# Rebalance of the first attention pass: norm split between ScalarE and VectorE, mask bank, load order, and TensorE/GpSimd/VectorE issue order

A Trainium2 kernel in raw Bass, reviewed for correctness before it was run.

## The reference

~~~python
import numpy as np
import jax
import jax.numpy as jnp
def _softmax(x, axis=-1):
    return jax.nn.softmax(x, axis=axis)
def _gelu(x):
    return jax.nn.gelu(x, approximate=True)
def _silu(x):
    return jax.nn.silu(x)
def _sigmoid(x):
    return jax.nn.sigmoid(x)
def _layernorm(x, axis=-1, eps=1e-05):
    m = jnp.mean(x, axis=axis, keepdims=True)
    v = jnp.var(x, axis=axis, keepdims=True)
    return (x - m) / jnp.sqrt(v + eps)
def _scatter_add(tgt, idx, src, axis=0):
    return tgt.at[idx].add(src)
def _segment_sum(src, seg, n):
    return jax.ops.segment_sum(src, seg, n)
kernel_name = 'mk_adaln_d1_jaxref_r8_2db6c0'
def setup_inputs(seed: int=0):
    np.random.seed(seed)
    _w = jnp.asarray
    def _L0_attn_setup():
        import jax, jax.numpy as jnp
        import numpy as np
        BH = 32
        BW = 32
        key = jax.random.key(seed)
        k1, k2, k3, k4 = jax.random.split(key, 4)
        B, S, K, N = (2, 256, 512, 512)
        data = jax.random.normal(k1, (B, S, K), dtype=jnp.float32)
        weight = jax.random.normal(k2, (N, K), dtype=jnp.float32) * 0.02
        bias = jax.random.normal(k3, (N,), dtype=jnp.float32) * 0.02
        Nb, Kb = (N // BH, K // BW)
        block_on = jax.random.uniform(k4, (Nb, Kb)) < 0.3
        mask = jnp.repeat(jnp.repeat(block_on, BH, axis=0), BW, axis=1).astype(jnp.int32)
        return {'data': data, 'mask': mask, 'weight': weight, 'bias': bias}
    _L0_attn_in = _L0_attn_setup()
    def _L0_ffn_setup():
        import jax, jax.numpy as jnp
        import numpy as np
        DIM = 512
        HID = 1376
        R = 16
        SCALING = 32.0 / 16.0
        def _lora_linear(x, w, a, b):
            base = jnp.einsum('bsd,od->bso', x, w)
            low = jnp.einsum('bsr,or->bso', jnp.einsum('bsd,rd->bsr', x, a), b)
            return base + low * SCALING
        key = jax.random.key(seed)
        ks = jax.random.split(key, 10)
        s_in = 1.0 / np.sqrt(DIM)
        s_hid = 1.0 / np.sqrt(HID)
        return {'x': jax.random.normal(ks[0], (4, 256, DIM), jnp.float32), 'w1': jax.random.normal(ks[1], (HID, DIM), jnp.float32) * s_in, 'w3': jax.random.normal(ks[2], (HID, DIM), jnp.float32) * s_in, 'w2': jax.random.normal(ks[3], (DIM, HID), jnp.float32) * s_hid, 'lora_A1': jax.random.normal(ks[4], (R, DIM), jnp.float32) * s_in, 'lora_B1': jax.random.normal(ks[5], (HID, R), jnp.float32) * 0.02, 'lora_A3': jax.random.normal(ks[6], (R, DIM), jnp.float32) * s_in, 'lora_B3': jax.random.normal(ks[7], (HID, R), jnp.float32) * 0.02, 'lora_A2': jax.random.normal(ks[8], (R, HID), jnp.float32) * s_hid, 'lora_B2': jax.random.normal(ks[9], (DIM, R), jnp.float32) * 0.02}
    _L0_ffn_in = _L0_ffn_setup()
    _L0_c = _w((lambda *s: np.random.randn(*s).astype(np.float32) * 0.05)(2, 512))
    _L0_wmod = _w((lambda *s: np.random.randn(*s).astype(np.float32) * 0.05)(512, 6 * 512) * 512 ** (-0.5))
    _d = {'L0_attn_data': _L0_attn_in['data'], 'L0_attn_mask': _L0_attn_in['mask'], 'L0_attn_weight': _L0_attn_in['weight'], 'L0_attn_bias': _L0_attn_in['bias'], 'L0_ffn_w1': _L0_ffn_in['w1'], 'L0_ffn_w3': _L0_ffn_in['w3'], 'L0_ffn_w2': _L0_ffn_in['w2'], 'L0_ffn_lora_A1': _L0_ffn_in['lora_A1'], 'L0_ffn_lora_B1': _L0_ffn_in['lora_B1'], 'L0_ffn_lora_A3': _L0_ffn_in['lora_A3'], 'L0_ffn_lora_B3': _L0_ffn_in['lora_B3'], 'L0_ffn_lora_A2': _L0_ffn_in['lora_A2'], 'L0_ffn_lora_B2': _L0_ffn_in['lora_B2'], 'L0_c': _L0_c, 'L0_wmod': _L0_wmod}
    _x0 = _d['L0_attn_data']
    _d['L0_attn_data'] = jax.random.normal(jax.random.fold_in(jax.random.key(seed), 1), (2, 512, 512), dtype=_x0.dtype)
    del _x0
    return _d
def reference(L0_attn_data, L0_attn_mask, L0_attn_weight, L0_attn_bias, L0_ffn_w1, L0_ffn_w3, L0_ffn_w2, L0_ffn_lora_A1, L0_ffn_lora_B1, L0_ffn_lora_A3, L0_ffn_lora_B3, L0_ffn_lora_A2, L0_ffn_lora_B2, L0_c, L0_wmod):
    def _L0_attn_ref(data, mask, weight, bias):
        import jax, jax.numpy as jnp
        import numpy as np
        BH = 32
        BW = 32
        N, K = weight.shape
        Nb, Kb = (N // BH, K // BW)
        bm = mask.reshape(Nb, BH, Kb, BW).sum(axis=(1, 3)) > 0
        wb = weight.reshape(Nb, BH, Kb, BW) * bm[:, None, :, None].astype(weight.dtype)
        w = wb.reshape(N, K)
        out = jnp.einsum('bsk,nk->bsn', data, w) + bias
        return out
    def _L0_ffn_ref(x, w1, w3, w2, lora_A1, lora_B1, lora_A3, lora_B3, lora_A2, lora_B2):
        import jax, jax.numpy as jnp
        import numpy as np
        DIM = 512
        HID = 1376
        R = 16
        SCALING = 32.0 / 16.0
        def _lora_linear(x, w, a, b):
            base = jnp.einsum('bsd,od->bso', x, w)
            low = jnp.einsum('bsr,or->bso', jnp.einsum('bsd,rd->bsr', x, a), b)
            return base + low * SCALING
        h1 = _lora_linear(x, w1, lora_A1, lora_B1)
        h3 = _lora_linear(x, w3, lora_A3, lora_B3)
        g = jax.nn.silu(h1) * h3
        return _lora_linear(g, w2, lora_A2, lora_B2)
    x = L0_attn_data
    mod = (_silu(L0_c) @ L0_wmod).reshape(L0_c.shape[0], 6, 1, -1)
    sa, ca, ga, sb, cb, gb = (mod[:, 0], mod[:, 1], mod[:, 2], mod[:, 3], mod[:, 4], mod[:, 5])
    ga = (2 * (ga >= 0) - 1) * jnp.maximum(jnp.abs(ga), 0.25)
    gb = (2 * (gb >= 0) - 1) * jnp.maximum(jnp.abs(gb), 0.25)
    h = _layernorm(x, axis=-1) * (1 + ca) + sa
    x = x + ga * _L0_attn_ref(h, L0_attn_mask, L0_attn_weight, L0_attn_bias)
    h = _layernorm(x, axis=-1) * (1 + cb) + sb
    x = x + gb * _L0_ffn_ref(h, L0_ffn_w1, L0_ffn_w3, L0_ffn_w2, L0_ffn_lora_A1, L0_ffn_lora_B1, L0_ffn_lora_A3, L0_ffn_lora_B3, L0_ffn_lora_A2, L0_ffn_lora_B2)
    return x
_drawn_inputs = setup_inputs
def setup_inputs(seed=0):
    import zlib
    import numpy as np
    out = dict(_drawn_inputs(seed))
    spreads = {}
    factors = {'L0_attn_bias': 8.0}
    for name, (base, spread) in spreads.items():
        noise = np.random.default_rng([zlib.crc32(name.encode()), seed]).standard_normal(out[name].shape)
        drawn = base * np.exp(spread * noise) if base else spread * noise
        out[name] = jnp.asarray(drawn.astype(out[name].dtype))
    for name, factor in factors.items():
        out[name] = (out[name] * factor).astype(out[name].dtype)
    return out
~~~

## The kernel before

This version passed the check below.

Parts that the change does not touch are left out, as marked.

~~~python
from contextlib import ExitStack
import numpy as np
import concourse.bass as bass
from concourse import mybir
P = 128
ALU = mybir.AluOpType
ACT = mybir.ActivationFunctionType
AX = mybir.AxisListType
F32 = mybir.dt.float32
F32R = mybir.dt.float32r
I32 = mybir.dt.int32
B, S, D, HID, R = 2, 512, 512, 1376, 16
BLOCK = 32
SCALING = 32.0 / 16.0
EPS = 1e-05
GATE_MIN = 0.25
KT = D // P
T = S // P
TILES = B * T
NORMS = 2 * TILES
HT = -(-HID // P)
WIDTH = [min(P, HID - j * P) for j in range(HT)]
NB = D // BLOCK
HALF = D // 2
SLOTS = 4
EARLY_TILES = 2
WARM_MATMULS = 28
RANKS = 4 * R
QUAD = 32
SHIFT_A, SCALE_A, GATE_A, SHIFT_F, SCALE_F, GATE_F = range(6)
A2_COLS = -(-HT // 2) * P
LORA_B2, LORA_B13 = 0, 2 * D
LORA_A13 = LORA_B13 + HID
LORA_A2 = LORA_A13 + D
LORA_COLS = LORA_A2 + A2_COLS
LORA_FIRST, LORA_EARLY = 2, 4
LORA_CUTS = [(LORA_B13, LORA_B13 + 3 * P), (LORA_A13, LORA_A2), (LORA_A2, LORA_A2 + P), (LORA_B2, LORA_B13),
             (LORA_B13 + 3 * P, LORA_A13), (LORA_A2 + P, LORA_COLS)]
LORA_A = (1, 2, 5)
BLOCK_ONES, KEEP_B, KEEP_A = 0, P, P + 1
HALF_ON = P + 2
KEEP_BIAS = P + 4
IDENT = P + 6
MOD_C = IDENT + P
CONST_COLS = MOD_C + B * KT
PASSES = [(0, 0), (1, 0), (0, 1), (1, 1)]
CHUNKS = 12
LOW_DVE = (8, 9, 10, 11)
WHOLE_DVE = (4, 5, 6, 7, 9, 11)
X1_POOL = (4, 5, 6, 7)
TURN_BANKS = (1, 0, 2, 3)
GATE_COPIES = T
CENTRED = {0: 2, 1: 2, 4: 4, 5: 4, 6: 6, 8: 8, 9: 8, 10: 10}
NORMS_ACT = (2, 5, 8)
NORMS_DVE = (2, 3, 4)
X2_POOL = (0, 1, 2)
STEP_TURN = {3: 0, 4: 1, 5: 2, 6: 3}
MERGES = [("merge", r) for r in range(3 * HT)]
FIRST_MERGES = 2
FILL_H = 2
def side_jobs():
    jobs = [MERGES[2]]
    for s in range(HT):
        jobs += MERGES[3 * (s + 1):3 * (s + 2)]
        if s in STEP_TURN:
            jobs.append(("turn", STEP_TURN[s]))
    return jobs
SIDE_JOBS = side_jobs()
SIDE = {job: n for n, job in enumerate(SIDE_JOBS)}
def build(nc, x, mask, weight, bias, ffn, lora, wmod, consts, out):
    x_rows = x.rearrange("(b p t) d -> b p t d", b=B, p=P)
    out_rows = out.rearrange("b (p t) d -> b p t d", p=P)
    wmod_rows = wmod.rearrange("(k p) n -> p k n", p=P)
    with ExitStack() as ctx:
        def sb(name, shape, dt=F32, at=ctx):
            return at.enter_context(nc.sbuf_tensor(name, shape, dt))
        def sem(name):
            return ctx.enter_context(nc.semaphore(name))
# ... lines 79 to 130 left out
        acc = [ctx.enter_context(nc.psum_tensor(f"acc{t}", [P, D], F32)) for t in range(T)]
        up_a = ctx.enter_context(nc.psum_tensor("up_a", [P, S], F32))
        up_b = ctx.enter_context(nc.psum_tensor("up_b", [P, S], F32))
        side = [ctx.enter_context(nc.psum_tensor(f"side{n}", [P, 512], F32)) for n in range(2)]
# ... lines 135 to 208 left out
        x2_by_dve = sem("x2_by_dve")
        stored = sem("stored")
        def f32(ap):
            return ap.bitcast(F32)
        def weight_parts(r):
            j, n = divmod(r, 3)
            if n < 2:
                half = slice(n * KT // 2, (n + 1) * KT // 2)
                src = raw[:, r % SLOTS, 0:KT * WIDTH[j]].rearrange("p (k m n) -> p k m n", k=KT // 2, m=2)
                return src, up_hi[j][:, half], up_lo[j][:, half]
            return raw[0:WIDTH[j], r % SLOTS], down_hi[j][0:WIDTH[j]], down_lo[j][0:WIDTH[j]]
        def lora_place(n):
            lo, hi = LORA_CUTS[n]
            return lora_raw[:, lo:hi]
        front = [up_a, up_b, *side]
        def turn_bank(q):
            i, k = divmod(q, KT)
            return (acc[k], acc[TURN_BANKS[k]], (up_a, up_b, *side)[k])[i]
        def attn_bank(b, t):
            return acc[t] if b else front[t]
        def mask_bank(k):
            return acc[0] if k >= 2 else side[0]
        def mod_out_at(second, f):
            if second:
                return up_a[:, f * P:(f + 1) * P]
            return acc[0][:, 2 * P:3 * P] if f else up_b[:, 0:P]
        def cols_at(second, f):
            if second:
                return up_a[:, HALF + f * P:HALF + (f + 1) * P]
            return acc[0][:, 3 * P:4 * P] if f else up_a[:, 0:P]
        def mods_done(q):
            i, k = divmod(q, KT)
            return 3 if PASSES[i][1] else 1 + k // 2
        def merge_bank(r):
            return side[r] if r < FIRST_MERGES else side[SIDE[("merge", r)] % 2]
        def whole_place(q):
            return {2 * KT - 2: g, 2 * KT - 1: gate_row}[q][:] if q in (2 * KT - 2, 2 * KT - 1) else hbuf[:, q % 2]
        def low_done(q):
            by_dve = sum(n in LOW_DVE for n in range(q + 1))
            return (low_by_dve, by_dve) if q in LOW_DVE else (low_by_pool, q + 1 - by_dve)
        def h_done(q):
            by_dve = sum(n in WHOLE_DVE for n in range(q + 1))
            return (h_by_dve, by_dve) if q in WHOLE_DVE else (h_ready, q + 1 - by_dve)
        def x1_done(n):
            by_pool = sum(m in X1_POOL for m in range(n + 1))
            return (x1_by_pool, by_pool) if n in X1_POOL else (x1_by_dve, n + 1 - by_pool)
        def x2_done(n):
            by_pool = sum(m in X2_POOL for m in range(n + 1))
            return (x2_by_pool, by_pool) if n in X2_POOL else (x2_by_dve, n + 1 - by_pool)
        def gate_rows_out(n):
            return (acc[0][:, P:2 * P], front[1][:, 0:P])[n]
        block = ctx.enter_context(nc.Block())
        @block.sync
        def _(sp):
            def load_x(b):
                for t in range(T):
                    sp.dma_start(xt[:, b, t], x_rows[b, :, t]).then_inc(x_loaded[b][t], 16)
            def load_attention(k):
                sp.dma_start(mask_sb[:, k], mask[:, k]).then_inc(mask_loaded[k], 16)
                sp.dma_start(wa[:, k], weight[:, k]).then_inc(wa_loaded[k], 16)
            def load_lora(n):
                lo, hi = LORA_CUTS[n]
                sp.dma_start(lora_place(n), lora[:, lo:hi]).then_inc(lora_loaded[n], 16)
            def load_mod(lo, hi, loaded):
                sp.dma_start(wmod_sb[:, :, lo * D:hi * D], wmod_rows[:, :, lo * D:hi * D]).then_inc(loaded, 16)
            def load_first_mod(f):
                at = slice(f * D, (f + 1) * D)
                sp.dma_start(wmod_sb[:, :, at], wmod_rows[:, :, at]).then_inc(wmod_a_loaded[f], 16)
            load_x(0)
            sp.dma_start(mask_sb[:, 0], mask[:, 0]).then_inc(mask_loaded[0], 16)
            load_first_mod(0)
            sp.dma_start(wa[:, 0], weight[:, 0]).then_inc(wa_loaded[0], 16)
            load_attention(1)
            load_first_mod(1)
            load_attention(2)
            load_attention(3)
            load_mod(GATE_A, SHIFT_F, wmod_ga_loaded)
            load_x(1)
            for n in range(LORA_FIRST):
                load_lora(n)
            load_mod(SHIFT_F, GATE_F, wmod_f_loaded)
            for r in range(3 * HT):
                if r == 2:
                    load_mod(GATE_F, GATE_F + 1, wmod_gf_loaded)
                    for n in range(LORA_FIRST, len(LORA_CUTS)):
                        load_lora(n)
                if r >= SLOTS:
                    sp.wait_ge(w_ready, r - SLOTS + 1)
                sp.dma_start(raw[:, r % SLOTS], ffn[r]).then_inc(raw_loaded[r % SLOTS], 16)
            sp.wait_ge(gates_ready, 2)
            sp.wait_ge(*low_done(2 * KT - 1))
            sp.wait_ge(*low_done(CHUNKS + T - 1))
            for b in reversed(range(B)):
                for q in range(KT):
                    row = q * QUAD + b
                    sp.dma_start(gate_row_f[b][:, q * P:(q + 1) * P],
                                 gates_f[row:row + 1].unsqueeze(1).broadcast_to([1, P, P])
                                 ).then_inc(gate_row_loaded[b], 16)
            for n in range(TILES):
# ... lines 308 to 311 left out
        def _(pool):
# ... lines 313 to 315 left out
            nc.gpsimd.memset(f32(ones[:]), 1.0).then_inc(ones_ready, 1)
            def root(n, count):
                pool.wait_ge(moments_ready, n + count)
                at = slice(n, n + count)
                nc.gpsimd.tensor_scalar(rstd[:, at], moments[:, at, 1], EPS, None, ALU.add
                                        ).then_inc(variance_ready, count)
                pool.wait_ge(variance_ready, n + count)
                nc.gpsimd.tensor_tensor(rstd[:, at], rstd[:, at], exponent[:, 0:count], ALU.pow
                                        ).then_inc(rstd_ready, count)
            def low(q):
                i, k = divmod(q, KT)
                b, _ = PASSES[i]
                pool.wait_ge(high_ready, q + 1)
                if q < CHUNKS:
                    pool.wait_ge(*h_done(q))
                    src, tile = whole_place(q), (slice(None), k)
                else:
# ... lines 333 to 336 left out
            def spread(j):
                w = WIDTH[j]
                pool.wait_ge(parts_ready, 1 if j < 3 else len(LORA_CUTS))
                pool.wait_ge(half_on_ready, 1)
                if j:
                    pool.wait_ge(merge_out, 3 * (j - 1) + 2)
                for n in range(2):
                    nc.gpsimd.tensor_scalar(b13[:, n, 0:w],
                                            f32(parts[:, LORA_B13 + j * P:LORA_B13 + j * P + w]),
                                            half_on[:, n:n + 1], None, ALU.mult).then_inc(b13_ready, 1)
            def add_x1(n):
                b, t = divmod(n, T)
                pool.wait_ge(attn_gated, n + 1)
                nc.gpsimd.tensor_tensor(xt[:, b, t], mid[n % T], xt[:, b, t], ALU.add).then_inc(x1_by_pool, 1)
            def add_x2(n):
                b, t = divmod(n, T)
                pool.wait_ge(down_gated, n + 1)
                nc.gpsimd.tensor_tensor(xt[:, b, t], raw[:, t], xt[:, b, t], ALU.add).then_inc(x2_by_pool, 1)
            def gate_weight(j):
                w = WIDTH[j]
                dst = gated_sum[j % 2][0:w]
                pool.wait_ge(gate_row_loaded[1], 16 * KT)
                pool.wait_ge(w_ready, 3 * j + 3)
                if j >= 2:
                    pool.wait_ge(gated_low_ready, j - 1)
                nc.gpsimd.tensor_tensor(dst, f32(down_hi[j][0:w]), f32(down_lo[j][0:w]), ALU.add
                                        ).then_inc(down_summed, 1)
                pool.wait_ge(down_summed, j + 1)
                nc.gpsimd.tensor_tensor(dst, dst, gate_row_f[1][0:w], ALU.mult).then_inc(down_weight_gated, 1)
            def gated_low(j):
                w = WIDTH[j]
                pool.wait_ge(gated_high_ready, j + 1)
                nc.gpsimd.tensor_tensor(down_lo[j][0:w], gated_sum[j % 2][0:w], f32(down_hi[j][0:w]), ALU.subtract
                                        ).then_inc(gated_low_ready, 1)
            def masked_weight_low(k):
                pool.wait_ge(wa_high_ready, k + 1)
                nc.gpsimd.tensor_tensor(wa_lo[k][:], wa[:, k], f32(wa_hi[k][:]), ALU.subtract).then_inc(wa_ready, 1)
            pool.wait_ge(ones_ready, 1)
            pool.wait_ge(exponent_ready, 1)
            root(0, 2)
            root(2, 2)
            pool.wait_ge(rstd_ready, 4)
            masked_weight_low(0)
            low(0)
            masked_weight_low(1)
            low(1)
            masked_weight_low(2)
            low(2)
            root(T, 2)
            masked_weight_low(3)
            root(T + 2, 2)
            low(3)
            spread(0)
            low(KT)
            low(KT + 1)
            low(KT + 2)
            low(KT + 3)
            root(2 * T, 2)
            root(2 * T + 2, 2)
            spread(1)
            for n in range(T, TILES):
                add_x1(n)
            spread(2)
            spread(3)
            root(3 * T, 2)
            root(3 * T + 2, 2)
            spread(4)
            spread(5)
            low(12)
            spread(6)
            low(13)
            spread(7)
            low(14)
            spread(8)
            low(15)
            spread(9)
            spread(10)
# ... lines 414 to 423 left out
        def _(act):
# ... lines 425 to 439 left out
            def mod_evacuate():
                act.wait_ge(mod_out, 3)
                nc.scalar.activation(mod_rows[:, 1], up_a[:, 0:HALF], ACT.Copy).then_inc(mod_rows_ready, 1)
            def norm(n):
                i, t = divmod(n, T)
                act.wait_ge(centre_ready, CENTRED[n])
                if i:
                    act.wait_ge(turned, KT * i)
# ... lines 448 to 463 left out
            def whole(q):
# ... lines 465 to 468 left out
                nc.scalar.activation(whole_place(q), turn_bank(q)[:], ACT.Identity, bias=bias_col, scale=scale
                                     ).then_inc(h_ready, 1)
            def modulate_tile(t):
                b, second = PASSES[3]
# ... lines 473 to 475 left out
                for k in range(KT):
                    last = nc.scalar.activation(
                        work[:, t, k * P:(k + 1) * P], src[:, k * P:(k + 1) * P], ACT.Identity,
                        bias=shift[:, second, k, b:b + 1], scale=one_plus[:, second, k, b:b + 1])
                last.then_inc(h_ready, 1)
                act.wait_ge(*h_done(CHUNKS + t))
                act.wait_ge(attn_out, TILES)
                nc.scalar.activation(ht_hi[b][:, :, t * P:(t + 1) * P], work[:, t].rearrange("p (k s) -> p k s", k=KT),
# ... lines 484 to 493 left out
            def gate_size(n):
                act.wait_ge(gate_out, n + 1)
                if n:
                    act.wait_ge(gates_ready, 1)
                nc.scalar.activation(gate_abs[:], gate_rows_out(n), ACT.Abs, scale=2.0
                                     ).then_inc(gate_abs_ready, 1)
# ... lines 500 to 503 left out
            def masked_weight_high(k):
                act.wait_ge(wa_masked, k + 1)
                nc.scalar.activation(wa_hi[k][:], wa[:, k], ACT.Copy).then_inc(wa_high_ready, 1)
            bias_high()
            norm(0)
            norm(1)
            first_mod_evacuate(0)
            masked_weight_high(0)
            high(0)
            whole(0)
            masked_weight_high(1)
            high(1)
            whole(1)
            first_mod_evacuate(1)
            masked_weight_high(2)
            high(2)
            whole(2)
            masked_weight_high(3)
            high(3)
            whole(3)
            norm(T)
            gate_size(0)
            norm(T + 1)
            norm(T + 2)
            lora_high(0)
            high(4)
            high(5)
            high(6)
            high(7)
            for n in range(1, len(LORA_CUTS)):
                lora_high(n)
            mod_evacuate()
            norm(2 * T)
            norm(2 * T + 1)
            gate_size(1)
            norm(2 * T + 2)
            weight_high(0)
            weight_high(1)
            high(8)
            high(9)
            whole(8)
            high(10)
            high(11)
            whole(10)
            weight_high(2)
# ... lines 549 to 569 left out
        def _(dve):
            nc.vector.memset(f32(ht_lo[1][:, 0]), 1.0).then_inc(warm_ready, 1)
            def moment(n):
                i, t = divmod(n, T)
                b, second = PASSES[i]
# ... lines 575 to 582 left out
                nc.vector.bn_aggr(moments[:, n], stats[:, n % 2]).then_inc(moments_ready, 1)
            def norm(n):
                i, t = divmod(n, T)
                b, _ = PASSES[i]
# ... lines 587 to 589 left out
                nc.vector.tensor_scalar(work[:, t], xt[:, b, t], moments[:, n, 0:1], rstd[:, n:n + 1],
                                        ALU.subtract, ALU.mult).then_inc(normed, 1)
            def centres(n):
                dve.wait_ge(rstd_ready, n + 2)
                at = slice(n, n + 2)
                nc.vector.scalar_tensor_tensor(centre[:, at], moments[:, at, 0], -1.0, rstd[:, at],
                                               ALU.mult, ALU.mult).then_inc(centre_ready, 2)
            def low(q):
                i, k = divmod(q, KT)
                b, _ = PASSES[i]
                dve.wait_ge(high_ready, q + 1)
                dve.wait_ge(*h_done(q))
                nc.vector.tensor_tensor(ht_lo[b][:, k], whole_place(q), f32(ht_hi[b][:, k]), ALU.subtract
                                        ).then_inc(low_by_dve, 1)
            def whole(q):
# ... lines 605 to 610 left out
                nc.vector.tensor_scalar(whole_place(q), turn_bank(q)[:], one_plus[:, second, k, b:b + 1],
                                        shift[:, second, k, b:b + 1], ALU.mult, ALU.add).then_inc(h_by_dve, 1)
            def first_columns(f):
                dve.wait_ge(cols_out, 1 + f)
                src = cols_at(0, f).rearrange("p (v c b) -> p v c b", v=2, c=2)
# ... lines 616 to 630 left out
            def mask_on(k):
                blocks = slice(k * NB, (k + 1) * NB)
                dve.wait_ge(mask_out, k + 1)
                nc.vector.tensor_scalar(block_on[:, blocks], mask_bank(k)[:, blocks], 0.0, None, ALU.is_gt
                                        ).then_inc(block_on_ready, 1)
            def mask_weight(k):
                blocks = slice(k * NB, (k + 1) * NB)
                dve.wait_ge(block_on_ready, k + 1)
# ... lines 639 to 642 left out
            def gates_of(n):
# ... lines 644 to 648 left out
                nc.vector.scalar_tensor_tensor(dst[:], gate_abs[:], 2 * GATE_MIN, dst[:], ALU.max, ALU.mult
                                               ).then_inc(gates_ready, 1)
            def gate_copy(q):
                dve.wait_ge(spread_out, 1)
# ... lines 653 to 677 left out
            def merge(r):
                src, _, _ = weight_parts(r)
                rows = WIDTH[r // 3] if r % 3 == 2 else P
                cols = D if r % 3 == 2 else KT * WIDTH[r // 3]
                dve.wait_ge(raw_loaded[r % SLOTS], 16 * (r // SLOTS + 1))
                dve.wait_ge(merge_out, r + 1)
                w = raw[0:rows, r % SLOTS, 0:cols]
                nc.vector.scalar_tensor_tensor(w, merge_bank(r)[0:rows, 0:cols], SCALING, w,
                                               ALU.mult, ALU.add).then_inc(merged, 1)
            def weight_low(r):
                src, high, low_part = weight_parts(r)
                dve.wait_ge(w_high_ready, r + 1)
                nc.vector.tensor_tensor(low_part, src, f32(high), ALU.subtract).then_inc(w_ready, 1)
            def down_end(n):
                b, t = divmod(n, T)
                dve.wait_ge(down_out, n + 1)
                if b:
                    nc.vector.tensor_tensor(xt[:, b, t], acc[t][:], xt[:, b, t], ALU.add).then_inc(x2_by_dve, 1)
                    return
                dve.wait_ge(gate_row_loaded[b], 16 * KT)
                nc.vector.tensor_tensor(raw[:, t], acc[t][:], gate_row_f[b][:], ALU.mult).then_inc(down_gated, 1)
                if n in X2_POOL:
                    return
                dve.wait_ge(down_gated, n + 1)
                nc.vector.tensor_tensor(xt[:, b, t], raw[:, t], xt[:, b, t], ALU.add).then_inc(x2_by_dve, 1)
            moment(0)
            moment(1)
            moment(2)
            centres(0)
            moment(3)
            dve.wait_ge(const_loaded, 16)
            nc.vector.tensor_copy(half_on[:], const[:, HALF_ON:HALF_ON + 2]).then_inc(half_on_ready, 1)
            bias_part()
            mask_sum(0)
            norm(2)
            norm(3)
            mask_on(0)
            mask_weight(0)
            first_columns(0)
            mask_sum(1)
            mask_on(1)
            mask_weight(1)
            mask_sum(2)
            mask_on(2)
            first_columns(1)
            mask_weight(2)
            mask_sum(3)
            mask_on(3)
            mask_weight(3)
            moment(4)
            moment(5)
            moment(6)
            centres(T)
            moment(7)
            gates_of(0)
            centres(T + 2)
            norm(T + 3)
            for q in TURN_BANKS:
                gate_copy(q)
            lora_part(0)
            whole(4)
            whole(5)
            whole(6)
            whole(7)
            attn_gate(0)
            attn_gate(1)
            attn_gate(2)
            attn_gate(3)
            add_x1(0)
            add_x1(1)
            add_x1(2)
            add_x1(3)
            moment(2 * T)
            moment(2 * T + 1)
            moment(2 * T + 2)
            moment(2 * T + 3)
            centres(2 * T)
            columns()
            lora_part(1)
            centres(2 * T + 2)
            norm(2 * T + 3)
            gates_of(1)
            merge(0)
            merge(1)
            for n in range(LORA_FIRST, LORA_EARLY):
                lora_part(n)
            weight_low(0)
            weight_low(1)
            whole(9)
            low(8)
            low(9)
            attn_gate(T)
            whole(11)
            low(10)
            low(11)
            merge(2)
            attn_gate(T + 1)
            merge(3)
            attn_gate(T + 2)
            merge(4)
            weight_low(2)
            weight_low(3)
            attn_gate(T + 3)
            weight_low(4)
            for s in range(B * HT):
                w = WIDTH[s % HT]
                more = s + 1 < HT
                if 0 < s <= HT - 1:
                    weight_low(3 * (s + 1) - 1)
                if more and s:
                    merge(3 * (s + 1))
                    merge(3 * (s + 1) + 1)
                    weight_low(3 * (s + 1))
                    weight_low(3 * (s + 1) + 1)
                dve.wait_ge(silu_ready, s + 1)
                dve.wait_ge(h3_out, s + 1)
                nc.vector.tensor_tensor(g[0:w], up_b[0:w], g[0:w], ALU.mult).then_inc(g_ready, 1)
                if more:
                    merge(3 * (s + 1) + 2)
                dve.wait_ge(g_high_ready, s + 1)
                nc.vector.tensor_tensor(g_lo[s % 2][0:w], g[0:w], f32(g_hi[s % 2][0:w]),
                                        ALU.subtract).then_inc(g_low_ready, 1)
                if s == 0:
                    for n in range(LORA_EARLY, len(LORA_CUTS)):
                        lora_part(n)
                if s == 1:
                    for n in range(3 * T, 4 * T):
                        moment(n)
                if s in (1, 2):
                    n = 3 * T + 2 * (s - 1)
                    norm(n)
                    norm(n + 1)
                if s == HT:
                    for n in range(T):
# ... lines 812 to 815 left out
        def _(pe):
            def free_side(job):
                n = SIDE[job]
                if n < 2:
                    pe.wait_ge(*h_done(CHUNKS - 2 + n))
                else:
                    kind, index = SIDE_JOBS[n - 2]
                    if kind == "turn":
                        pe.wait_ge(*h_done(CHUNKS + index))
                    else:
                        pe.wait_ge(merged, index + 1)
                return side[n % 2]
            def turn(q):
                i, k = divmod(q, KT)
                pe.wait_ge(normed_by_act, NORMS_ACT[i])
                pe.wait_ge(normed, NORMS_DVE[i])
                if i == 1:
                    pe.wait_ge(gate_row_ready, k + 1)
# ... lines 834 to 836 left out
                elif i == 2 and k == 1:
                    pe.wait_ge(gates_ready, 2)
                elif i == 2:
                    pe.wait_ge(merged, k - 1)
# ... lines 841 to 844 left out
            def turn_tile(t):
                dst = free_side(("turn", t))
                pe.wait_ge(normed, NORMS_DVE[-1] + t + 1)
                for k in range(KT):
                    last = nc.tensor.transpose(dst[:, k * P:(k + 1) * P], work[:, t, k * P:(k + 1) * P], ident)
                last.then_inc(turned, 1)
            def fill(count):
                for _ in range(count):
                    nc.tensor.matmul(side[1][:], ht_lo[1][:, 0, 0:P], ht_lo[1][:, 0], start=True, stop=True)
            def mod_products(second, f):
                if second:
                    pe.wait_ge(wmod_f_loaded, 16)
                    pe.wait_ge(attn_gated, 1)
                else:
                    pe.wait_ge(wmod_a_loaded[f], 16)
                    if f:
                        pe.wait_ge(*h_done(0))
                dst = mod_out_at(second, f)
                for k in range(KT):
                    for q in range(4):
                        at = (SHIFT_F * D if second else 0) + f * D + q * P
                        last = nc.tensor.matmul(dst[q * QUAD:(q + 1) * QUAD], silu_c[:, k],
                                                wmod_sb[:, k, at:at + P], start=(k == 0), stop=(k == KT - 1))
                if f or not second:
                    last.then_inc(mod_out, 1)
            def first_columns(f):
                pe.wait_ge(mod_rows_ready, 1 + f)
                nc.tensor.transpose(cols_at(0, f), mod_rows[:, 0, f * P:(f + 1) * P], ident).then_inc(cols_out, 1)
# ... lines 873 to 877 left out
            def gate_rows(n):
                vector = GATE_F if n else GATE_A
                if n:
                    pe.wait_ge(wmod_gf_loaded, 16)
                    pe.wait_ge(attn_gated, 2)
                else:
                    pe.wait_ge(wmod_ga_loaded, 16)
                    pe.wait_ge(block_on_ready, KT)
# ... lines 886 to 888 left out
                        last = nc.tensor.matmul(gate_rows_out(n)[q * QUAD:(q + 1) * QUAD], silu_c[:, k],
                                                wmod_sb[:, k, at:at + P], start=(k == 0), stop=(k == KT - 1))
                last.then_inc(gate_out, 1)
            def gate_spread():
                pe.wait_ge(gates_ready, 1)
                pe.wait_ge(cols_ready, 2)
                pe.wait_ge(h_ready, KT)
                for b in range(B):
                    for q in range(KT):
                        rows = slice(q * QUAD, (q + 1) * QUAD)
                        row = q * QUAD + b
                        last = nc.tensor.matmul(acc[q][:, (2 + b) * P:(3 + b) * P],
                                                ident[rows, row:row + 1].broadcast_to([QUAD, P]), gates_a[rows],
                                                start=True, stop=True)
                last.then_inc(spread_out, 1)
            def mask_blocks(k):
                blocks = slice(k * NB, (k + 1) * NB)
                pe.wait_ge(mask_summed, k + 1)
                if k:
                    pe.wait_ge(block_on_ready, k)
                if k >= 2:
                    pe.wait_ge(h_ready, 1)
                nc.tensor.matmul(mask_bank(k)[:, blocks], const[:, BLOCK_ONES:BLOCK_ONES + P], mask_part[:, blocks],
                                 start=True, stop=True).then_inc(mask_out, 1)
            def attend_bias(b, ts=range(T)):
                if b:
                    pe.wait_ge(gate_row_ready, GATE_COPIES)
                for t in ts:
                    if b:
                        pe.wait_ge(*h_done(KT + TURN_BANKS.index(t)))
                    rows = slice(t * QUAD, (t + 1) * QUAD)
                    nc.tensor.matmul(attn_bank(b, t)[:], ones[rows], bias_parts[rows], start=True, stop=False)
            def attend(b, k, m, ts=range(T)):
                if m == 0:
                    pe.wait_ge(high_ready, KT * b + k + 1)
                    if b == 0:
                        pe.wait_ge(wa_high_ready, k + 1)
                elif m == 1:
                    if b == 0:
                        pe.wait_ge(wa_ready, k + 1)
                else:
                    pe.wait_ge(*low_done(KT * b + k))
                h, w = ((ht_hi, wa_hi), (ht_hi, wa_lo), (ht_lo, wa_hi))[m]
# ... lines 932 to 946 left out
            def merge(r):
                j, n = divmod(r, 3)
                w = WIDTH[j]
                if r < FIRST_MERGES:
                    pe.wait_ge(attn_gated, T)
                    pe.wait_ge(parts_ready, 2)
                else:
                    free_side(("merge", r))
                dst = merge_bank(r)
# ... lines 956 to 980 left out
            def down(s, t):
                b, j = divmod(s, HT)
                w = WIDTH[j]
                pe.wait_ge(g_low_ready, s + 1)
                pe.wait_ge(*((gated_low_ready, j + 1) if b else (w_ready, 3 * j + 3)))
                if j == 0:
                    pe.wait_ge(*((down_gated, t + 1) if b else (attn_gated, T + t + 1)))
                hi, lo = (h[s % 2][0:w, t * P:(t + 1) * P] for h in (g_hi, g_lo))
                nc.tensor.matmul(acc[t][:], hi, down_hi[j][0:w], start=(j == 0), stop=False)
                nc.tensor.matmul(acc[t][:], hi, down_lo[j][0:w], start=False, stop=False)
                last = nc.tensor.matmul(acc[t][:], lo, down_hi[j][0:w], start=False, stop=(j == HT - 1))
                if j == HT - 1:
                    last.then_inc(down_out, 1)
            pe.wait_ge(warm_ready, 1)
            for _ in range(WARM_MATMULS):
                nc.tensor.matmul(acc[0][:], ht_lo[1][:, 0, 0:P], ht_lo[1][:, 0], start=True, stop=True)
            pe.wait_ge(silu_c_ready, 1)
            mask_blocks(0)
            mod_products(0, 0)
            turn(0)
            first_columns(0)
            turn(1)
            turn(2)
            fill(FILL_H)
            mask_blocks(1)
            pe.wait_ge(ones_ready, 1)
            pe.wait_ge(bias_ready, 1)
            pe.wait_ge(cols_ready, 1)
            pe.wait_ge(block_on_ready, 2)
            attend_bias(0)
            attend(0, 0, 0)
            turn(3)
            attend(0, 0, 1)
            mod_products(0, 1)
            attend(0, 0, 2)
            first_columns(1)
            mask_blocks(2)
            attend(0, 1, 0)
            attend(0, 1, 1)
            mask_blocks(3)
            attend(0, 1, 2)
            attend(0, 2, 0)
            attend(0, 2, 1)
            gate_rows(0)
            attend(0, 2, 2)
            gate_spread()
            attend(0, 3, 0)
            turn(4)
            turn(5)
            turn(6)
            turn(7)
            attend_last(0)
            attend_bias(1, TURN_BANKS[:3])
            attend(1, 0, 0, TURN_BANKS[:3])
            attend_bias(1, TURN_BANKS[3:])
            attend(1, 0, 0, TURN_BANKS[3:])
            attend(1, 0, 1)
            attend(1, 0, 2)
            mod_products(1, 0)
            mod_products(1, 1)
            attend(1, 1, 0)
            columns()
            attend(1, 1, 1)
            attend(1, 1, 2)
            gate_rows(1)
            attend(1, 2, 0)
            merge(0)
            merge(1)
# ... lines 1049 to 1051 left out
            turn(11)
            attend(1, 2, 1)
            attend(1, 2, 2)
            attend_last(1)
            pe.wait_ge(parts_ready, LORA_EARLY)
            merge(2)
            for s in range(B * HT):
                more = s + 1 < HT
                if s == HT:
                    pe.wait_ge(high_ready, CHUNKS + T)
                    pe.wait_ge(low_by_pool, CHUNKS + T - len(LOW_DVE))
                pe.wait_ge(*((silu_ready, s) if s else h_done(2 * KT)))
                up(s, 0, up_a, h1_out)
                if more and s != 1:
                    merge(3 * (s + 1))
                    merge(3 * (s + 1) + 1)
                pe.wait_ge(*((g_ready, s) if s else h_done(2 * KT + 1)))
                up(s, 1, up_b, h3_out)
                if s == 1:
# ... lines 1071 to 1082 left out
def launch_inputs(x, mask, weight, bias, w1, w3, w2, a1, b1, a3, b3, a2, b2, c, wmod):
# ... lines 1084 to 1090 left out
    def stack(rows):
        return np.tile(rows, (RANKS // R, 1))
# ... lines 1093 to 1115 left out
    return {
# ... lines 1117 to 1119 left out
        "bias": np.tile(bias, (2, 1)),
# ... lines 1121 to 1125 left out
def kernel(L0_attn_data, L0_attn_mask, L0_attn_weight, L0_attn_bias, L0_ffn_w1, L0_ffn_w3, L0_ffn_w2,
# ... lines 1127 to 1135 left out
    for name, a in launch_inputs(*(np.asarray(g) for g in given)).items():
        a = np.ascontiguousarray(a)
        arrays[f"in_{name}"] = a
        args[name] = nc.dram_tensor(f"in_{name}", a.shape, mybir.dt.from_np(a.dtype), kind="ExternalInput").ap()
    out = nc.dram_tensor("out", (B, S, D), F32, kind="ExternalOutput").ap()
# ... lines 1141 to 1143 left out
~~~

## The change

The change shortens the path from the first attention pass to the second. Tile 6's normalisation moves from ScalarE to VectorE, which removes one pair of `centres`. The mask block sums for k >= 2 move to `acc[1]`, so they no longer share a bank with the second modulation product. Batch 1's rows load before the gate weights, and the engine streams are re-ordered so gate rows, gate spread and the low parts do not delay the critical work.

~~~diff
--- before.py
+++ after.py
@@ -49,11 +49,11 @@
 WHOLE_DVE = (4, 5, 6, 7, 9, 11)
 X1_POOL = (4, 5, 6, 7)
 TURN_BANKS = (1, 0, 2, 3)
 GATE_COPIES = T
-CENTRED = {0: 2, 1: 2, 4: 4, 5: 4, 6: 6, 8: 8, 9: 8, 10: 10}
-NORMS_ACT = (2, 5, 8)
-NORMS_DVE = (2, 3, 4)
+CENTRED = {0: 2, 1: 2, 4: 4, 5: 4, 8: 6, 9: 6, 10: 8}
+NORMS_ACT = (2, 4, 7)
+NORMS_DVE = (2, 4, 5)
 X2_POOL = (0, 1, 2)
 STEP_TURN = {3: 0, 4: 1, 5: 2, 6: 3}
 MERGES = [("merge", r) for r in range(3 * HT)]
 FIRST_MERGES = 2
@@ -226,9 +226,9 @@
             return (acc[k], acc[TURN_BANKS[k]], (up_a, up_b, *side)[k])[i]
         def attn_bank(b, t):
             return acc[t] if b else front[t]
         def mask_bank(k):
-            return acc[0] if k >= 2 else side[0]
+            return acc[1] if k >= 2 else side[0]
         def mod_out_at(second, f):
             if second:
                 return up_a[:, f * P:(f + 1) * P]
             return acc[0][:, 2 * P:3 * P] if f else up_b[:, 0:P]
@@ -281,10 +281,10 @@
             load_attention(1)
             load_first_mod(1)
             load_attention(2)
             load_attention(3)
+            load_x(1)
             load_mod(GATE_A, SHIFT_F, wmod_ga_loaded)
-            load_x(1)
             for n in range(LORA_FIRST):
                 load_lora(n)
             load_mod(SHIFT_F, GATE_F, wmod_f_loaded)
             for r in range(3 * HT):
@@ -382,11 +382,12 @@
             low(1)
             masked_weight_low(2)
             low(2)
             root(T, 2)
+            low(3)
+            root(T + 2, 2)
+            pool.wait_ge(gates_ready, 1)
             masked_weight_low(3)
-            root(T + 2, 2)
-            low(3)
             spread(0)
             low(KT)
             low(KT + 1)
             low(KT + 2)
@@ -521,11 +522,10 @@
             masked_weight_high(3)
             high(3)
             whole(3)
             norm(T)
+            norm(T + 1)
             gate_size(0)
-            norm(T + 1)
-            norm(T + 2)
             lora_high(0)
             high(4)
             high(5)
             high(6)
@@ -718,21 +718,21 @@
             mask_on(1)
             mask_weight(1)
             mask_sum(2)
             mask_on(2)
+            mask_weight(2)
             first_columns(1)
-            mask_weight(2)
             mask_sum(3)
             mask_on(3)
             mask_weight(3)
             moment(4)
             moment(5)
             moment(6)
+            moment(7)
             centres(T)
-            moment(7)
+            norm(T + 2)
+            norm(T + 3)
             gates_of(0)
-            centres(T + 2)
-            norm(T + 3)
             for q in TURN_BANKS:
                 gate_copy(q)
             lora_part(0)
             whole(4)
@@ -776,10 +776,10 @@
             attn_gate(T + 2)
             merge(4)
             weight_low(2)
             weight_low(3)
+            weight_low(4)
             attn_gate(T + 3)
-            weight_low(4)
             for s in range(B * HT):
                 w = WIDTH[s % HT]
                 more = s + 1 < HT
                 if 0 < s <= HT - 1:
@@ -906,9 +906,9 @@
                 pe.wait_ge(mask_summed, k + 1)
                 if k:
                     pe.wait_ge(block_on_ready, k)
                 if k >= 2:
-                    pe.wait_ge(h_ready, 1)
+                    pe.wait_ge(*h_done(1))
                 nc.tensor.matmul(mask_bank(k)[:, blocks], const[:, BLOCK_ONES:BLOCK_ONES + P], mask_part[:, blocks],
                                  start=True, stop=True).then_inc(mask_out, 1)
             def attend_bias(b, ts=range(T)):
                 if b:
@@ -1008,24 +1008,24 @@
             pe.wait_ge(cols_ready, 1)
             pe.wait_ge(block_on_ready, 2)
             attend_bias(0)
             attend(0, 0, 0)
+            mod_products(0, 1)
             turn(3)
+            mask_blocks(2)
             attend(0, 0, 1)
-            mod_products(0, 1)
+            first_columns(1)
             attend(0, 0, 2)
-            first_columns(1)
-            mask_blocks(2)
+            mask_blocks(3)
             attend(0, 1, 0)
             attend(0, 1, 1)
-            mask_blocks(3)
             attend(0, 1, 2)
             attend(0, 2, 0)
             attend(0, 2, 1)
+            attend(0, 2, 2)
             gate_rows(0)
-            attend(0, 2, 2)
+            attend(0, 3, 0)
             gate_spread()
-            attend(0, 3, 0)
             turn(4)
             turn(5)
             turn(6)
             turn(7)
~~~

## The check

The check is the build for the chip, then a run in the instruction-level simulator with its race detector on. The run must end, and the outputs must be finite and agree with the reference within bounds. The ways it can end:

A. it passes
B. a data race: two accesses to the same memory (SBUF, PSUM or DRAM) that nothing orders, a PSUM bank conflict among them
C. a semaphore race: a wait that different increments can meet, or an increment or clear that is not ordered with a wait and can change what the wait sees
D. deadlock or hang: instructions wait on each other for ever, whether the build finds the cycle, the simulator stops, or the run times out
E. NaN or inf turns up in an output or on the way
F. wrong values: finite, but they differ from the reference by more than the check allows
G. a read of memory that was never written or still holds another tile's data, or an access out of bounds
H. the build refuses the kernel: no space, an operand or instruction that the hardware rules do not allow, or a check of the builder such as low-precision accumulation
I. the chip stops the program with an error

## The review, before the run

**Norm counts.** ScalarE now runs norms 0, 1 | 4, 5 | 8, 9, 10, so the cumulative counts are 2, 4, 7, matching `NORMS_ACT`. VectorE runs 2, 3 | 6, 7 | 11, giving 2, 4, 5, matching `NORMS_DVE`. `turn_tile` waits for `NORMS_DVE[-1] + t + 1`, which is 6 to 9 for norms 12 to 15. The remaining `centres` calls are 0, T, 2T and 2T+2, so `centre_ready` goes 2, 4, 6, 8. `CENTRED` asks 2, 2, 4, 4, 6, 6, 8, and every ScalarE norm has a key. Columns 6 and 7 of `centre` are never written, and their only shown reader, ScalarE `norm(6)`, is gone.

**work and xt for tile 6.** VectorE `norm(T + 2)` overwrites `work[:, 2]`. It needs `turned` at 4 and `rstd_ready` at 7 or more. Its wait lines are hidden, but the same function already served tile 7. ScalarE `norm(10)` rewrites that slot after `turned` 8. GpSimd `add_x1(6)` writes `xt` after `attn_gated` 7, which VectorE raises after its own norm.

**acc[1] as mask bank.** Earlier use is `turn(1)`, read by `high(1)` then `whole(1)` on ScalarE. `pe.wait_ge(*h_done(1))` resolves to `h_ready` 2, after both reads. `mask_blocks(3)` waits `block_on_ready` 3, after `mask_on(2)` has read the bank. The next writer is `gate_spread`. It follows `gate_rows(0)`, which waits `block_on_ready` 4, so `mask_on(3)` is done. `turn(4)` also uses `acc[1]`, after `gate_row_ready` 1, and `gate_copy(1)` is first in `TURN_BANKS`. No accumulation group is open in the bank when the mask matmul clears its bits.

**acc[0].** `mod_products(0, 1)` waits `h_done(0)`. ScalarE evacuates, and PE `first_columns(1)` waits `mod_rows_ready` 2. VectorE reads the columns before `mask_on(3)`, so `block_on_ready` 4 covers that read before `gate_rows(0)`. `attend(0, 2, 2)` also reaches it through `low_done(2)`, `whole(2)` and `cols_ready` 2. `gate_spread` waits `gates_ready` 1, `cols_ready` 2 and `h_ready` 4.

**Cycle, front part.** PE `mask_blocks(2)` needs ScalarE `whole(1)`, which needs `wa_masked` 2. That comes from `mask_out` 2, issued before `attend_bias(0)`. VectorE `mask_weight(2)` needs only `mask_out` 3 and its load. VectorE `first_columns(1)` needs PE `first_columns(1)`, which follows `attend(0, 0, 1)` (`wa_ready` 1) and the ScalarE evacuation placed before `masked_weight_high(2)`. PE issues `first_columns(1)` before `mask_blocks(3)`, which needs `mask_summed` 4, so VectorE can get there.

**Cycle, new GpSimd wait.** `pool.wait_ge(gates_ready, 1)` comes after `root(T + 2, 2)`, which VectorE `norm(6)` and `norm(7)` need before `gates_of(0)`. `low(3)` needs `high(3)` and `whole(3)`, and neither needs `wa_ready` 4. `gates_of(0)` needs `gate_size(0)`, then `gate_rows(0)`, then `wa_ready` 3 and `low_done(2)`, all earlier in the GpSimd stream. Only `attend_last(0)` needs `wa_ready` 4, and it sits after the gate work. `low_by_pool` still rises in q order and `wa_ready` in k order.

**weight_low(4) before attn_gate(T + 3).** It waits `w_high_ready` 5, hence `merged` 5, and `merge(4)` is already earlier on VectorE. PE's `merge(4)` follows `up(0, 0, …)` and waits on no late `attn_gated`. `down(0, 3)` needs `attn_gated` 8 but also `g_low_ready` 1, which VectorE raises later. `w_ready` order is unchanged. Part of the ScalarE stream here is not shown. The old code already needed `weight_high(4)` before VectorE's first `g`, so a dependence on `attn_gate(T + 3)` is unlikely.

**Loads.** `load_x(1)` has its own semaphores per tile and no wait ahead of it. Moving it changes only timing.

**Numerics.** Tile 6 uses `(x - mean) * rstd` on VectorE, as tile 7 did. No shape or dtype changes.

The place deserving least trust is the re-use of `acc[1]` and `acc[0]` among mask, columns and gates. Each hand-over traced above is ordered.

Chances: A 0.88, B 0.04, C 0.01, D 0.03, E 0.01, F 0.01, G 0.01, H 0.005, I 0.005.

Forecast: A

## The result

The version passed the check. It also gave the right result on a Trainium2 chip.

## An earlier try

An earlier version of this change failed with a data race:

~~~text
PsumBankConflict: PSUM bank conflict (core 0): Activation READ(acc0) and the earlier PE WRITE(acc0) both use PSUM bank 0, partitions 0-31, and nothing orders them: the earlier instruction is PE instruction #90 and engine Activation is only synchronized with PE instructions through #85. Two engines may not access one 2048-byte PSUM bank within the same 32-partition quadrant at the same time, reads included and whether or not their bytes overlap (here partitions 0-127 on PE and 0-127 on Activation): the bank is one single-ported RAM per partition and the hardware does not arbitrate. On trn2 the NEFF runs to completion and NRT reports TRAINIUM_NC_ERROR_TYPE_PSUM_COLLISION (NRT_EXEC_COMPLETED_WITH_ERR, code 1004), a colliding read can return corrupted data and a colliding Activation or DVE write is mostly dropped; measured for every pairing of a PE write, an Activation read or write and a DVE read or write in one block, clean across quadrants and across banks. Order the two with a semaphore wait, or put them on different banks. (neuron-cc's scheduler fences such pairs, in a pass concourse does not run; Tile serializes the accesses to each PSUM bank.)
[cut]
~~~

From that version to this one:

~~~diff
--- before.py
+++ after.py
@@ -221,19 +221,19 @@
             lo, hi = LORA_CUTS[n]
             return lora_raw[:, lo:hi]
         front = [up_a, up_b, *side]
         def turn_bank(q):
             i, k = divmod(q, KT)
             return (acc[k], acc[TURN_BANKS[k]], (up_a, up_b, *side)[k])[i]
         def attn_bank(b, t):
             return acc[t] if b else front[t]
         def mask_bank(k):
-            return acc[0] if k >= 2 else side[0]
+            return acc[1] if k >= 2 else side[0]
         def mod_out_at(second, f):
             if second:
                 return up_a[:, f * P:(f + 1) * P]
             return acc[0][:, 2 * P:3 * P] if f else up_b[:, 0:P]
         def cols_at(second, f):
             if second:
                 return up_a[:, HALF + f * P:HALF + (f + 1) * P]
             return acc[0][:, 3 * P:4 * P] if f else up_a[:, 0:P]
         def mods_done(q):
@@ -901,19 +901,19 @@
                                                 ident[rows, row:row + 1].broadcast_to([QUAD, P]), gates_a[rows],
                                                 start=True, stop=True)
                 last.then_inc(spread_out, 1)
             def mask_blocks(k):
                 blocks = slice(k * NB, (k + 1) * NB)
                 pe.wait_ge(mask_summed, k + 1)
                 if k:
                     pe.wait_ge(block_on_ready, k)
                 if k >= 2:
-                    pe.wait_ge(h_ready, 1)
+                    pe.wait_ge(*h_done(1))
                 nc.tensor.matmul(mask_bank(k)[:, blocks], const[:, BLOCK_ONES:BLOCK_ONES + P], mask_part[:, blocks],
                                  start=True, stop=True).then_inc(mask_out, 1)
             def attend_bias(b, ts=range(T)):
                 if b:
                     pe.wait_ge(gate_row_ready, GATE_COPIES)
                 for t in ts:
                     if b:
                         pe.wait_ge(*h_done(KT + TURN_BANKS.index(t)))
                     rows = slice(t * QUAD, (t + 1) * QUAD)
~~~

## Which parts matter

Each of these was run through the same check:

- the change without its part at lines 53 to 55 (from `CENTRED = {0: 2, 1: 2, 4: 4, 5: 4, 6: 6, 8: 8, 9: 8, 10: 10}`) of the kernel before: deadlocked ("DeadlockException: Deadlock detected! / simulate(): machine quiescent with 5 timeline(s) still parked — deadlock: /   core 0 I-1525: parked on SemWait { wait: SyncWait { sync_type: semaphore, id: 168, ant_name: Some("normed_by_act"), wait_mode: sem_ge_imm, wait_value: Some(5), wait_reg: None }, receive_overhead_ns: 12 }")
- the change without its part at lines 780 to 910 (from `attn_gate(T + 3)`) of the kernel before: failed with a data race ("PsumBankConflict: PSUM bank conflict (core 0): PE WRITE(acc1) and the earlier Activation READ(acc1) both use PSUM bank 1, partitions 0-31, and nothing orders them: the earlier instruction is Activation instruction #16 and engine PE is only synchronized with Activation instructions through #13. Two engines may not access one 2048-byte PSUM bank within the same 32-partition quadrant at the same time, reads included and whether or not their bytes overlap (here partitions 0-127 on Activation and 0-127 on PE): the bank is one single-ported RAM per partition a")

## Why

**Mask bank after the re-order.** The old PE order put `mask_blocks(2)` behind `first_columns(1)`. That call waits on `pe.wait_ge(mod_rows_ready, 1 + f)`, value 2, so ScalarE had already evacuated `acc[0]`. The new order issues `mod_products(0, 1)`, `turn(3)`, `mask_blocks(2)`, and only later `first_columns(1)`.

The earlier try kept `acc[0]` as mask bank in this order, with only `pe.wait_ge(h_ready, 1)`. The tool reported Activation READ(acc0) against PE instruction #90, with Activation synchronised only through #85.

Take `turn` and `attend(…, m)` as four PE instructions each (their bodies are partly left out) and do not count waits. The stream up to `attend(0, 0, 0)` is then 28 + 1 + 16 + 4 + 1 + 4 + 4 + 2 + 1 + 4 + 4 = 69. `mod_products(0, 1)` ends at 85, `turn(3)` at 89, and `mask_blocks(2)` is 90. The fit is exact: ScalarE's read waits for the modulation product, and nothing holds the mask matmul off the bank. The columns differ, but the bank does not.

**acc[1] and its wait.** `turn(1)` fills `acc[1]`, and `whole(1)` reads it on ScalarE. `pe.wait_ge(*h_done(1))` resolves to `h_ready` 2, since neither 0 nor 1 is in `WHOLE_DVE`.

With the part that holds this wait left out, the run failed: PE WRITE(acc1) against Activation #16, PE synchronised only through #13. After `whole(0)`, ScalarE issues `masked_weight_high(1)`, `high(1)` and `whole(1)`. If `high` is one instruction, #13 is `whole(0)` and #16 is `whole(1)`. So the bank change needs the wait change as well.

Later users of `acc[1]` are ordered. `mask_blocks(3)` waits `block_on_ready` 3, after `mask_on(2)` has read the bank. `gate_spread` follows `gate_rows(0)`, which waits `block_on_ready` 4, after `mask_on(3)`.

**Norm counts.** ScalarE now runs norms 0, 1 | 4, 5 | 8, 9, 10, and VectorE runs 2, 3 | 6, 7 | 11. This gives `NORMS_ACT = (2, 4, 7)` and `NORMS_DVE = (2, 4, 5)`.

With the old three tables, the run deadlocked on `normed_by_act`, wait value 5. That wait is PE's `turn(4)`, since `NORMS_ACT[1]` was 5. The fifth ScalarE norm is `norm(2 * T)`, which stands after `mod_evacuate()` in ScalarE's stream. `mod_evacuate` waits `mod_out` 3, from `mod_products(1, 1)`, which PE issues after `turn(4)`. So PE waits for ScalarE, and ScalarE's next norm waits for PE. The old `CENTRED[10]` of 10 could not be met either, as `centre_ready` now ends at 8; that run did not get so far.

**New GpSimd wait.** `pool.wait_ge(gates_ready, 1)` stands after `root(T + 2, 2)`. VectorE's `norm(T + 2)` and `norm(T + 3)` need that `rstd`, and they precede `gates_of(0)`. With the wait above `root(T + 2, 2)`, GpSimd and VectorE would wait on each other (not run).

Of GpSimd's masked-weight and low-part counts, PE before `gate_rows(0)` needs at most `wa_ready` 3 and `low_done(2)`, both earlier on GpSimd. An `attend(0, 3, 1)` moved ahead of `gate_rows(0)` would close a cycle through `wa_ready` 4 (not run).

**Not settled.** No run isolates the GpSimd wait, the load order, or the move of `weight_low(4)`. The passing run covers them only together.

## On a chip

This version also gave the right result on a Trainium2 chip, so for that run nothing is left open about values; the speed is not shown. The Trainium skill's PSUM page ties the collision error to two engines accessing one bank and quadrant at the same time, so a chip run in which an unordered pair happens not to overlap may show nothing. The race-detector pass is therefore the stronger evidence for the orderings, and the chip run agrees with it.

## The review in hindsight

The forecast was right, and the deciding step was the `acc[1]` trace: "`pe.wait_ge(*h_done(1))` resolves to `h_ready` 2, after both reads." The review went on to `mask_on(2)`, `mask_on(3)`, `gate_spread` and `turn(4)`, so it covered the bank's users up to `turn(4)`. It named that re-use as the place of least trust, and both race reports fall there. Its norm counts, 2, 4, 7 and 2, 4, 5, match the tables whose absence deadlocked.

One gap: it never said why the mask bank had to move. The new order puts `mask_blocks(2)` before `first_columns(1)`, whose `mod_rows_ready` wait used to cover ScalarE's read of `acc[0]`. Stating this would have tied the PE re-order, the bank change and the wait change together as one unit.

The argument on `weight_low(4)` ends in "unlikely", because part of ScalarE's stream is left out; that was a fair limit to state.

## What to carry to other kernels

When an engine's instructions are re-ordered, list the waits that each moved instruction used to stand behind, and check which bank reads those waits covered. Here moving a mask matmul ahead of one `mod_rows_ready` wait exposed `acc[0]`, and moving it to `acc[1]` required a different count. When work moves from one engine to another, recompute every cumulative wait table. With all three tables left old, the run deadlocked on a count that was one too high.
